# A change to a kernel

A Trainium2 kernel in raw Bass. Each change is traced through the code before it is run; then its result is given, and at the end why.

## The inputs

From the reference program:

~~~python
kernel_name = 'mk_decoder_preln_d1_seqx_r4_6ab490'
~~~

The reference program's inputs, by name, type and shape:

~~~text
x: float32 [8, 256, 512]
ctx_2048: float32 [8, 256, 512]
L0_attn_w_qkv: float32 [1536, 512]
L0_attn_w_out: float32 [512, 512]
L0_xattn_encoding: float32 [2, 1, 1, 512, 16]
L0_xattn_Wq: float32 [256, 256]
L0_xattn_bq: float32 [256]
L0_xattn_Wk: float32 [256, 256]
L0_xattn_bk: float32 [256]
L0_xattn_Wv: float32 [256, 256]
L0_xattn_bv: float32 [256]
L0_xattn_Wm: float32 [256, 256]
L0_xattn_bm: float32 [256]
L0_ffn_Wg: float32 [16, 512]
L0_ffn_W1: float32 [16, 352, 512]
L0_ffn_W3: float32 [16, 352, 512]
L0_ffn_W2: float32 [16, 512, 352]
L0_ffn_Ws1: float32 [704, 512]
L0_ffn_Ws3: float32 [704, 512]
L0_ffn_Ws2: float32 [512, 704]
~~~

## The kernel

This version passes the check below. Parts that the changes do not touch are left out, as marked.

~~~python
import numpy as np
import concourse.bass as bass
from concourse import mybir
from contextlib import ExitStack
P = 128
B, S, D = 8, 256, 512
T = B * S
NT = T // P
H = 16
G = 512
DC = D // P
HD = D // H
CH = S
CC = CH // P
XHD = CH // H
E, GR, EG = 16, 4, 4
TOPK, TOPK_G = 4, 2
SH = 2
EA = E + SH
I = 352
IC = (I + P - 1) // P
IP = IC * P
I_ROWS = [min(P, I - c * P) for c in range(IC)]
EW = 2 * DC * I
WC = EW + IC * D
# ... lines 26 to 28 left out
TILES = 2 * ((MAX_TILES + 1) // 2) + 4
OWNER = 16
CLEARS = 3
CT = -(-TILES // (CLEARS * T // G))
SPARE = TILES - T * TOPK // P
# ... lines 34 to 46 left out
class Chain:
    def __init__(self, engine, sem, per_round=0, turn=0):
        self.engine, self.sem, self.n = engine, sem, 0
# ... lines 50 to 54 left out
    def then_wait(self, instruction):
        self.engine.wait_ge(self.sem, self(instruction))
# ... lines 57 to 63 left out
def layer_norm(nc, name, x_sb, xn, ident, rows=None, source=None, before=lambda block: None, after=lambda block: None):
    with ExitStack() as ctx:
        sb = lambda n, s, d: ctx.enter_context(nc.sbuf_tensor(f"{name}_{n}", s, d))
        sem = lambda n: ctx.enter_context(nc.semaphore(f"{name}_{n}"))
# ... lines 68 to 72 left out
        pair = sb("pair", [P, 4, 2, D], F16)
# ... lines 74 to 78 left out
        block = ctx.enter_context(nc.Block())
        @block.sync
        def _(sp):
            if source is not None:
                for q in range(4):
                    sp.dma_start(x_sb[:, 4 * q:4 * q + 4, :],
                                 source[4 * q:4 * q + 4].rearrange("t p d -> p t d")).then_inc(loaded[q], 16)
        before(block)
        @block.vector
        def _(dve):
# ... lines 89 to 97 left out
            nc.vector.tensor_scalar(std[:, :], moments[:, :, 1], EPS, None, ALU.add).then_inc(moments_ready, 1)
            dve.wait_ge(std_ready, 1)
            link.then_wait(nc.vector.reciprocal(rstd[:, :], std[:, :]))
            def normalise(t):
                if t >= 4:
                    dve.wait_ge(low_ready, t - 3)
                nc.vector.tensor_scalar(norm[:, t % 4, :], x_sb[:, t, :], moments[:, t, 0:1], rstd[:, t:t + 1],
                                        ALU.subtract, ALU.mult).then_inc(norm_ready, 1)
            def keep_rows(t):
                dve.wait_ge(low_ready, t + 1)
                nc.vector.tensor_copy(rows[:, t, :, :], pair[:, t % 4, :, :]).then_inc(row_kept, 1)
            normalise(0)
            normalise(1)
            for t in range(NT):
# ... lines 112 to 114 left out
                nc.vector.tensor_tensor(pair[:, t % 4, 1, :], norm[:, t % 4, :], pair[:, t % 4, 0, :],
                                        ALU.subtract).then_inc(low_ready, 1)
# ... lines 117 to 121 left out
        def _(act):
            act.wait_ge(moments_ready, 1)
            nc.scalar.activation(std[:, :], std[:, :], ACT.Sqrt).then_inc(std_ready, 1)
            def keep(t):
                act.wait_ge(turn_ready, t + 1)
                nc.scalar.activation(
                    xn[:, :, :, t * P:(t + 1) * P].rearrange("p h c n -> p (h c) n"),
                    turned[:, t % 4, :, :, :].rearrange("p h c n -> p (h c) n"), ACT.Copy).then_inc(stored, 1)
            for t in range(NT):
                act.wait_ge(norm_ready, t + 1)
                if t >= 4:
                    act.wait_ge(turn_ready, t - 3)
                    if rows is not None:
                        act.wait_ge(row_kept, t - 3)
                nc.scalar.activation(pair[:, t % 4, 0, :], norm[:, t % 4, :], ACT.Copy).then_inc(high_ready, 1)
                if t >= 2:
                    keep(t - 2)
            keep(NT - 2)
            keep(NT - 1)
        @block.tensor
        def _(pe):
            for t in range(NT):
                pe.wait_ge(low_ready, t + 1)
                if t >= 4:
                    pe.wait_ge(stored, t - 3)
                for h in range(2):
                    for c in range(DC):
                        last = nc.tensor.transpose(turned[:, t % 4, h, c, :],
                                                   pair[:, t % 4, h, c * P:(c + 1) * P], ident[:, :])
                last.then_inc(turn_ready, 1)
        after(block)
class WeightSplit:
# ... lines 154 to 159 left out
    def __call__(self, jobs, block=None):
# ... lines 161 to 167 left out
    def programs(self, block, jobs, arrived, done):
        nc, loaded, high_ready, low_ready = self.nc, self.loaded, self.high_ready, self.low_ready
        @block.sync
        def _(sp):
            for n, (dram, raw, _pair) in enumerate(jobs):
                sp.dma_start(raw, dram).then_inc(loaded[n], 16)
        @block.scalar
        def _(act):
            for n, (_dram, raw, pair) in enumerate(jobs):
                act.wait_ge(loaded[n], arrived[n])
                nc.scalar.activation(pair[0], raw, ACT.Copy).then_inc(high_ready, 1)
        @block.gpsimd
        def _(pool):
            for n, (_dram, raw, pair) in enumerate(jobs):
                pool.wait_ge(high_ready, done + n + 1)
                nc.gpsimd.tensor_tensor(pair[1], raw, pair[0], ALU.subtract).then_inc(low_ready, 1)
def self_attention(nc, split, x_sb, ident, x_dram, wqkv_dram, wout_dram, slot_rows, slot_outs, cleared):
    SCALE = float(HD) ** -0.5
    with ExitStack() as ctx:
        sb = lambda n, s, d: ctx.enter_context(nc.sbuf_tensor(f"sa_{n}", s, d))
        pb = lambda n, s, d: ctx.enter_context(nc.psum_tensor(f"sa_{n}", s, d))
        sem = lambda n: ctx.enter_context(nc.semaphore(f"sa_{n}"))
        w = sb("w", [P, 2, DC, 3 * D], F16)
        wo = sb("wo", [P, 2, DC, D], F16)
        xn = sb("xn", [P, 2, DC, T], F16)
# ... lines 193 to 197 left out
        with ExitStack() as raws:
            raw = raws.enter_context(nc.sbuf_tensor("sa_raw", [P, DC, 3 * D], F32))
            rawo = raws.enter_context(nc.sbuf_tensor("sa_rawo", [P, DC, D], F32))
            jobs = [(wqkv_dram.rearrange("(c p) e -> p c e", p=P)[:, c], raw[:, c, :],
# ... lines 202 to 235 left out
            def _(pool):
                nc.gpsimd.memset(mask4[:, :, :], 0.0).then_inc(made, 1)
                nc.gpsimd.memset(mask2[:, :, :, :], 0.0).then_inc(made, 1)
                nc.gpsimd.memset(maskt[:, :, :], 0.0).then_inc(made, 1)
                nc.gpsimd.memset(identb[:, :], 0.0).then_inc(made, 1)
                nc.gpsimd.memset(ones[:, :], 1.0).then_inc(made_f, 1)
                nc.gpsimd.memset(zeros[:, :], 0.0).then_inc(made_f, 1)
                pool.wait_ge(made, 4)
                nc.gpsimd.affine_select(out=mask4[:, :, :], in_=mask4[:, :, :], compare_op=ALU.is_ge, fill=MASKED,
                                        base=0, pattern=[[0, 4], [-1, P]], channel_multiplier=1).then_inc(made_f, 1)
                nc.gpsimd.affine_select(out=mask2[:, :, 1, :], in_=mask2[:, :, 1, :], compare_op=ALU.is_ge, fill=MASKED,
                                        base=0, pattern=[[0, 2], [-1, P]], channel_multiplier=1).then_inc(made_f, 1)
                nc.gpsimd.affine_select(out=maskt[:, 0:3:2, :], in_=maskt[:, 0:3:2, :], compare_op=ALU.is_ge, fill=MASKED,
                                        base=0, pattern=[[0, 2], [1, P]], channel_multiplier=-1).then_inc(made_f, 1)
                nc.gpsimd.affine_select(out=identb[:, :], in_=identb[:, :], compare_op=ALU.not_equal, fill=1.0,
                                        base=0, pattern=[[-1, P]], channel_multiplier=1).then_inc(made_f, 1)
            @block.vector
            def _(dve):
                nc.vector.memset(ks[PB:PR, :, :], 1.0).then_inc(made_f, 1)
        block = ctx.enter_context(nc.Block())
# ... lines 256 to 339 left out
        def _(dve):
            dve.sem_inc(proj_free, 2)
            dve.sem_inc(norm_done, 1)
            with dve.Fori(0, T // G) as g:
                link = Chain(dve, dve_chain, DVE_LINKS, g)
                for u in range(2 * DC):
                    dve.wait_ge(high_ready, 2 * DC * g + u + 1)
                    nc.vector.tensor_tensor(qk[:, 1, u, :], proj[:, u % 2, :], qk[:, 0, u, :],
                                            ALU.subtract).then_inc(proj_free, 1)
# ... lines 349 to 365 left out
                link.then_wait(nc.vector.tensor_scalar(nmf[:, :, :], mx[:, :, :], -1.0, M_CLAMP, ALU.mult, ALU.min))
                nc.vector.tensor_scalar(nm[:, :, :], nmf[:, :, :], -M_CLAMP, None, ALU.max).then_inc(neg_ready, 1)
                for hq in range(4):
# ... lines 369 to 375 left out
                    nc.vector.tensor_tensor(yf[:, hq % 2, :], values, rden[:, :], ALU.mult).then_inc(norm_done, 1)
                for t in range(4):
                    dve.wait_ge(proj_done, UNITS * g + 12 + t + 1)
                    nc.vector.tensor_tensor(x_sb[:, 4 * g + t, :], proj[:, t % 2, :], x_sb[:, 4 * g + t, :],
                                            ALU.add).then_inc(proj_free, 1)
                assert link.n == DVE_LINKS
        @block.scalar
        def _(act):
            with act.Fori(0, T // G) as g:
                for u in range(2 * DC):
                    act.wait_ge(proj_done, UNITS * g + u + 1)
                    nc.scalar.activation(qk[:, 0, u, :], proj[:, u % 2, :], ACT.Copy).then_inc(high_ready, 1)
                act.wait_ge(mt_done, g + 1)
                nc.scalar.activation(mt[:, :], pv[0:H, 0:G // 2].bitcast(F16), ACT.Copy).then_inc(mt_ready, 1)
                def high(hq):
                    act.wait_ge(norm_done, 4 * g + hq + 2)
                    nc.scalar.activation(yt[:, 0, hq, :], yf[:, hq % 2, :], ACT.Copy).then_inc(y_high, 1)
                for p in range(PAIRS):
                    act.wait_ge(st_done, PAIRS * g + p + 1)
                    if p >= 4:
                        act.wait_ge(pv_done, 8 * g + p // 2 - 1)
                    nc.scalar.activation(pt[:, p % 4, :, 0:3 * P], sc[:, 2 * (p % 2):2 * (p % 2) + 2, 0:3 * P],
                                         ACT.Exp, scale=SCALE).then_inc(exp_done, 1)
                    if p % 4 == 3 and p > 3:
                        high(p // 4 - 1)
                high(3)
        @block.gpsimd
        def _(pool):
            with pool.Fori(0, T // G) as g:
                for hq in range(4):
                    pool.wait_ge(y_high, 4 * g + hq + 1)
                    nc.gpsimd.tensor_tensor(yt[:, 1, hq, :], yf[:, hq % 2, :], yt[:, 0, hq, :],
                                            ALU.subtract).then_inc(y_low, 1)
            pool.wait_ge(cleared, 16 * (CLEARS + 1) * T // G)
        @block.sync
        def _(sp):
            with sp.Fori(0, T // G) as g:
# ... lines 413 to 426 left out
                ).then_inc(cleared, 16)
                for k in range(CLEARS):
                    zero(slot_rows[bass.ds((g * CLEARS + k) * CT * P, CT * P)], zeros[:, :])
                share = SPARE // (T // G)
# ... lines 431 to 433 left out
def row_moments(nc, name, x_sb, mean, rstd):
    with ExitStack() as ctx:
        sb = lambda n, s, d: ctx.enter_context(nc.sbuf_tensor(f"{name}_{n}", s, d))
        sem = lambda n: ctx.enter_context(nc.semaphore(f"{name}_{n}"))
# ... lines 438 to 441 left out
        block = ctx.enter_context(nc.Block())
        @block.vector
        def _(dve):
            link = Chain(dve, dve_chain)
            for t in range(NT):
                link(nc.vector.bn_stats(stats[:, t, :], x_sb[:, t, :]))
            dve.wait_ge(dve_chain, NT)
            for t in range(NT):
                link(nc.vector.bn_aggr(moments[:, t, :], stats[:, t, :]))
            dve.wait_ge(dve_chain, 2 * NT)
            nc.vector.tensor_scalar(std[:, :], moments[:, :, 1], EPS, None, ALU.add).then_inc(moments_ready, 1)
            link(nc.vector.tensor_copy(mean[:, :], moments[:, :, 0]))
            dve.wait_ge(std_ready, 1)
            nc.vector.reciprocal(rstd[:, :], std[:, :])
        @block.scalar
        def _(act):
            act.wait_ge(moments_ready, 1)
            nc.scalar.activation(std[:, :], std[:, :], ACT.Sqrt).then_inc(std_ready, 1)
def cross_attention(nc, split, x_sb, ctx_dram, enc_dram, w_dram, b_dram, bv_dram, wm_dram, bm_dram, we_dram, we_pairs):
# ... lines 461 to 467 left out
    with ExitStack() as ctx:
        sb = lambda n, s, d: ctx.enter_context(nc.sbuf_tensor(f"ca_{n}", s, d))
        pb = lambda n, s, d: ctx.enter_context(nc.psum_tensor(f"ca_{n}", s, d))
        sem = lambda n: ctx.enter_context(nc.semaphore(f"ca_{n}"))
        w = sb("w", [P, 2, 3, CC, CH], F16)
        wm = sb("wm", [P, 2, 4, CH], F16)
        with ExitStack() as raws:
            raw = raws.enter_context(nc.sbuf_tensor("ca_raw", [P, 3, CC, CH], F32))
            rawm = raws.enter_context(nc.sbuf_tensor("ca_rawm", [P, 4, CH], F32))
            jobs = [(w_dram.rearrange("s (c p) e -> p s c e", p=P), raw[:, :, :, :], (w[:, 0], w[:, 1])),
# ... lines 478 to 483 left out
        xn = sb("xn", [P, 2, CC, G], F16)
# ... lines 485 to 529 left out
        w_loaded, w_stored = [sem(f"w_loaded{k}") for k in range(3)], [sem(f"w_stored{k}") for k in range(2)]
        w_high, w_low = sem("w_high"), sem("w_low")
        PRE_LINKS, DVE_LINKS = 1, 8
        with nc.Block() as block:
            @block.sync
            def _(sp):
                for f in range(2):
                    for j in range(8):
                        sp.dma_start(freq[j * XHD:(j + 1) * XHD, f, :], enc_dram[f]).then_inc(loads, 16)
                sp.dma_start(bqk[:, :], b_dram).then_inc(loads, 16)
                sp.dma_start(bm[:, :], bm_dram).then_inc(loads, 16)
                sp.dma_start(bv[:, :, :].rearrange("p h d -> p (h d)"), bv_dram).then_inc(loads, 16)
                sp.wait_ge(loads, 16 * 19)
            @block.gpsimd
            def _(pool):
                nc.gpsimd.memset(identh[:, :], 0.0).then_inc(made, 1)
                nc.gpsimd.memset(va[:, :, :, :], 1.0).then_inc(signed, 1)
                nc.gpsimd.memset(quot[:, :, :], 0.0).then_inc(signed, 1)
                pool.wait_ge(made, 1)
                nc.gpsimd.affine_select(out=identh[:, :], in_=identh[:, :], compare_op=ALU.not_equal, fill=1.0,
                                        base=0, pattern=[[-1, P]], channel_multiplier=1).then_inc(signed, 1)
                nc.gpsimd.iota(signi[:, :], pattern=[[0, 1]], base=0, channel_multiplier=1).then_inc(made, 1)
            @block.vector
            def _(dve):
                one_pair = float(np.array([1, 1], np.float16).view(np.float32)[0])
                for tile, rows, value in ((qs, PB, 0.0), (ks, PR, one_pair)):
                    nc.vector.memset(tile[4 * XHD:rows, :, :, :].rearrange("p s h n -> p (s h n)").bitcast(F32), value
                                     ).then_inc(signed, 1)
                dve.wait_ge(made, 2)
                nc.vector.tensor_scalar(signi[:, :], signi[:, :], 1, None, ALU.bitwise_and).then_inc(made, 1)
                dve.wait_ge(made, 3)
                nc.vector.tensor_scalar(sign[:, :], signi[:, :], 2.0, -1.0, ALU.mult, ALU.add).then_inc(made, 1)
                dve.wait_ge(made, 4)
                dve.wait_ge(loads, 16 * 19)
                nc.vector.tensor_scalar(freq[:, 1, :], freq[:, 1, :], sign[:, 0:1], None, ALU.mult).then_inc(made, 1)
        block = ctx.enter_context(nc.Block())
# ... lines 566 to 577 left out
        def _(pe):
            def turn(b, s, attend, maxima, projects, _pairs):
# ... lines 580 to 666 left out
        def _(dve):
            dve.sem_inc(turned_out, VR)
            dve.sem_inc(res_done, 2)
            def normalise(j, c):
                nc.vector.tensor_scalar(norm[:, j, :], x_sb[:, 2 * c + j, :], mean[:, bass.ds(2 * c + j, 1)],
                                        rstd[:, bass.ds(2 * c + j, 1)], ALU.subtract, ALU.mult).then_inc(norm_ready, 1)
            for j in range(CC):
                normalise(j, 0)
            def turn(b, s, attend, maxima, projects, pairs):
                c, e, f = b + 1, b + 2, b + 3
                link = Chain(dve, dve_chain, DVE_LINKS, b)
                def swap(u):
# ... lines 679 to 684 left out
                    nc.vector.tensor_tensor(rf[:, :], rf[:, :], freq[:, 1, :], ALU.mult).then_inc(swapped, 1)
                def add(u):
                    dve.wait_ge(swapped, 8 * e + 2 * u + 2)
                    dve.wait_ge(cosed, 4 * e + u + 1)
                    nc.vector.tensor_tensor(tf[:, u, :], tf[:, u, :], rf[:, :], ALU.add).then_inc(rotated, 1)
# ... lines 690 to 729 left out
                if maxima:
                    for kt in range(4):
                        dve.wait_ge(v_done, 4 * c + kt + 1)
                        nc.vector.tensor_tensor(va[:, kt, :, 0:XHD],
                                                proj[:, kt % 2, 0:CH].rearrange("p (h d) -> p h d", h=H), bv[:, :, :],
                                                ALU.add).then_inc(v_out, 1)
                if attend:
                    for oc in range(2):
                        dve.wait_ge(out_done, 2 * b + oc + 1)
                        nc.vector.scalar_tensor_tensor(x_sb[:, 2 * b + oc, :], proj[:, oc, :], bm[:, oc:oc + 1],
                                                       x_sb[:, 2 * b + oc, :], ALU.add, ALU.add).then_inc(res_done, 1)
# ... lines 741 to 743 left out
        def _(act):
            def split_piece(b, m):
                n = PIECES[m % NP][1]
                act.wait_ge(w_loaded[m % 3], 16 * (WP // 3 * b + m // 3 + 1))
                act.wait_ge(w_stored[m % 2], 16 * (WP // 2 * b + m // 2 + 1))
                nc.scalar.activation(wpair[:, m % 2, 0, 0:n], wraw[:, m % 3, 0:n], ACT.Copy).then_inc(w_high, 1)
            def x_high_part(j, c):
                act.wait_ge(norm_ready, 2 * c + j + 1)
                nc.scalar.activation(xn[:, 0, j, :], norm[:, j, :], ACT.Copy).then_inc(x_high, 1)
# ... lines 753 to 762 left out
            def turn(b, s, attend, maxima, projects, pairs):
# ... lines 764 to 803 left out
        def _(pool):
            def c_low_part(f, parity):
                pool.wait_ge(c_high, f + 1)
                nc.gpsimd.tensor_tensor(cx[:, parity, 1, :, :], rawc[:, :, :], cx[:, parity, 0, :, :],
                                        ALU.subtract).then_inc(c_low, 1)
            def x_low_part(j, f):
                pool.wait_ge(x_high, 2 * f + j + 1)
                nc.gpsimd.tensor_tensor(xn[:, 1, j, :], norm[:, j, :], xn[:, 0, j, :], ALU.subtract).then_inc(x_low, 1)
# ... lines 812 to 815 left out
            def turn(b, s, attend, maxima, projects, pairs):
                e, f = b + 2, b + 3
                def y_low_part(hq):
                    pool.wait_ge(y_high, 4 * b + hq + 1)
                    nc.gpsimd.tensor_tensor(yt[:, 1, hq, :], yf[:, hq % 2, :], yt[:, 0, hq, :],
                                            ALU.subtract).then_inc(y_low, 1)
                for qd in range(QUADS):
                    if attend and qd % 4 == 1 and qd > 4:
                        y_low_part(qd // 4 - 1)
                    if attend and qd >= FIRST_PIECE:
# ... lines 826 to 828 left out
                        nc.gpsimd.tensor_tensor(wpair[:, m % 2, 1, 0:n], wraw[:, m % 3, 0:n],
                                                wpair[:, m % 2, 0, 0:n], ALU.subtract).then_inc(w_low, 1)
                    if projects and qd in SWAP:
                        u = SWAP[qd]
                        pool.wait_ge(swapped, 8 * e + 2 * u + 1)
                        nc.gpsimd.tensor_tensor(tf[:, u, :], tf[:, u, :], freq[:, 0, :], ALU.mult).then_inc(cosed, 1)
                    if projects and qd in LOW:
                        u = LOW[qd]
                        pool.wait_ge(high_ready, 4 * e + u + 1)
                        nc.gpsimd.tensor_tensor(qk[:, 1, u, :], tf[:, u, :], qk[:, 0, u, :],
                                                ALU.subtract).then_inc(low_ready, 1)
# ... lines 840 to 848 left out
        def _(sp):
# ... lines 850 to 852 left out
            def load_piece(b, m):
                at, n = PIECES[m % NP]
                sp.dma_start(wraw[:, m % 3, 0:n], we_dram[2 * b + m // NP, :, at:at + n]).then_inc(w_loaded[m % 3], 16)
# ... lines 856 to 862 left out
            def turn(b, s, attend, maxima, projects, pairs):
# ... lines 864 to 897 left out
            all_turns(sp, turn)
            for k in range(2):
                sp.wait_ge(w_stored[k], 16 * (WP // 2 * B + 1))
                sp.wait_ge(w_loaded[k], 16 * (WP // 3 * B + 1))
# ... lines 902 to 907 stand in the diff
        sb = lambda n, s, d: ctx.enter_context(nc.sbuf_tensor(f"{name}_{n}", s, d))
        pb = lambda n, s, d: ctx.enter_context(nc.psum_tensor(f"{name}_{n}", s, d))
        pair = sb("pair", [P, 2, WC], F16)
        halves = [(0, EW), (EW, WC)]
        with nc.sbuf_tensor(f"{name}_raw", [P, WC], F32) as raw:
            beside([(we_dram[expert, :, a:b], raw[:, a:b], (pair[:, 0, a:b], pair[:, 1, a:b])) for a, b in halves])
        self.up = pair[:, :, 0:EW].rearrange("p h (c j i) -> p h c j i", c=DC, j=2)
        self.down = pair[:, :, EW:WC].rearrange("p h (c d) -> p h c d", c=IC)
        self.gate = sb("gate", [P, 2, G], F32)
        self.lin = sb("lin", [P, 2, G], F32)
        self.hf = sb("hf", [P, 2, G], F32)
# ... lines 919 to 929 stand in the diff
            pe.sem_inc(self.lin_done, 2)
        def hidden(g):
            for c in range(IC):
                n, rows = g * IC + c, I_ROWS[c]
                pe.wait_ge(self.lin_done, self.units + n + 1)
                for j in range(2):
                    last = split_product(nc, self.ab[0:rows, n % 2, j, :],
                                         lambda a, d: self.up[:, a, d, j, c * P:c * P + rows],
                                         lambda b, d: self.xn[:, b, d, g * G:(g + 1) * G], DC)
                last.then_inc(self.ab_done, 1)
        hidden(0)
        for g in range(self.ROUNDS):
# ... lines 942 to 948 stand in the diff
                    pe.wait_ge(self.added, self.tiles + n - 1)
                split_product(nc, self.yp[:, n % 2, :],
                              lambda a, c: self.ht[0:I_ROWS[c], g % 2, a, c, t * P:(t + 1) * P],
                              lambda b, c: self.down[0:I_ROWS[c], b, c, :], IC).then_inc(self.y_done, 1)
    def scalar(self, act):
        nc = self.nc
        for n in range(self.HIDDEN):
# ... lines 956 to 980 stand in the diff
                                     ALU.add).then_inc(self.added, 1)
def route_and_share(nc, split, sems, ident, x_sb, xn, rows, route, wg_dram, we_dram, slot_rows, cleared):
    with ExitStack() as ctx:
        sb = lambda n, s, d: ctx.enter_context(nc.sbuf_tensor(f"ro_{n}", s, d))
        pb = lambda n, s, d: ctx.enter_context(nc.psum_tensor(f"ro_{n}", s, d))
        sem = lambda n: ctx.enter_context(nc.semaphore(f"ro_{n}"))
        raw = sb("raw", [P, DC, E], F32)
# ... lines 988 to 991 left out
        shared = SharedExpert(nc, ctx, "sh0", E, xn, we_dram, sems, 0, normalise)
# ... lines 993 to 1001 left out
        before = sb("before", [P, E, E], BF16)
# ... lines 1003 to 1009 left out
        tiles = sb("tiles", [P, E], F32)
        ends = sb("ends", [P, E], F32)
        base = sb("base", [P, E], F32)
        ones = sb("ones", [P, E], F32)
        slot1 = sb("slot1", [P, NT, E], F32)
        top = sb("top", [P, NT, 8], F32)
        hit = sb("hit", [P, NT, E], F32)
        tile_no = sb("tile_no", [1, TILES], F32)
        passed = sb("passed", [1, TILES, E], F32)
        owner = sb("owner", [1, TILES], F32)
        packed = sb("packed", [1, TILES], F32)
        made, logits_ready, shifted, exped, chain = (
            sem("made"), sem("logits_ready"), sem("shifted"), sem("exped"), sem("chain"))
        masks_ready, placed, routed, sent = sem("masks_ready"), sem("placed"), sem("routed"), sem("sent")
        block = ctx.enter_context(nc.Block())
        @block.gpsimd
        def _(pool):
            nc.gpsimd.memset(before[:, :, :], 1.0).then_inc(made, 1)
            nc.gpsimd.memset(earlier[:, :], 1.0).then_inc(made, 1)
            nc.gpsimd.memset(every[:, :], 1.0).then_inc(made, 1)
            nc.gpsimd.iota(tile_no[:, :], pattern=[[1, TILES]], base=0, channel_multiplier=0,
                           allow_small_or_imprecise_dtypes=True).then_inc(made, 1)
            pool.wait_ge(made, 4)
            nc.gpsimd.affine_select(out=before[:, :, :], in_=before[:, :, :], compare_op=ALU.is_gt, fill=0.0,
                                    base=0, pattern=[[1, E], [-1, E]], channel_multiplier=0).then_inc(made, 1)
# ... lines 1035 to 1053 stand in the diff
            for t in range(NT):
                last = split_product(nc, logits[:, t, :], lambda a, c: xn[:, a, c, t * P:(t + 1) * P],
                                     lambda b, c: wg[:, b, c, :], DC)
            last.then_inc(logits_ready, 1)
            def between(g):
                if g != 0:
                    return
                pe.wait_ge(masks_ready, 1)
                flat = chosen16[:, :, :].rearrange("p t e -> p (t e)")
                nc.tensor.matmul(places[:, 0, :, :].rearrange("p t e -> p (t e)"), earlier[:, :], flat,
                                 start=True, stop=True)
                nc.tensor.matmul(places[:, 1, :, :].rearrange("p t e -> p (t e)"), every[:, :], flat,
                                 start=True, stop=True).then_inc(placed, 1)
            shared.tensor(pe, between)
        @block.vector
        def _(dve):
# ... lines 1070 to 1075 left out
            nc.vector.tensor_tensor(lg[:, :, :], logits[:, :, :], bc, ALU.subtract).then_inc(shifted, 1)
# ... lines 1077 to 1114 left out
            step(nc.vector.tensor_scalar(base[:, :], base[:, :], float(P), 1.0, ALU.mult, ALU.add))
            step(nc.vector.tensor_tensor(slot1[:, :, :], places[:, 0, :, :], tile_base[:, 0:NT, :], ALU.add))
            step(nc.vector.tensor_tensor(slot1[:, :, :], slot1[:, :, :],
                                         base[:, :].rearrange("p (o e) -> p o e", o=1).to_broadcast([P, NT, E]), ALU.add))
            step(nc.vector.tensor_tensor(slot1[:, :, :], slot1[:, :, :], chosen[:, :, :], ALU.mult))
            for t in range(NT):
                link(nc.vector.max(top[:, t, :], slot1[:, t, :]))
# ... lines 1122 to 1127 stand in the diff
                step(nc.vector.tensor_tensor(hit[:, :, :], slot1[:, :, :], tk, ALU.is_equal))
                step(nc.vector.tensor_tensor(hit[:, :, :], hit[:, :, :], s[:, :, :], ALU.mult))
                step(nc.vector.reduce_sum(route["weight"][:, :, k], hit[:, :, :], AX.X))
            step(nc.vector.tensor_copy(route["ends"][:, :], ends[0:1, :]))
            step(nc.vector.tensor_tensor(
                passed[:, :, :], tile_no[:, :].rearrange("p (t o) -> p t o", o=1).to_broadcast([1, TILES, E]),
                ends[0:1, :].rearrange("p (o e) -> p o e", o=1).to_broadcast([1, TILES, E]), ALU.is_ge))
            step(nc.vector.reduce_sum(owner[:, :], passed[:, :, :], AX.X))
            step(nc.vector.tensor_scalar(owner[:, :], owner[:, :], float(E - 1), None, ALU.min))
            step(nc.vector.scalar_tensor_tensor(packed[:, 0:TILES - 2], owner[:, 2:TILES], float(OWNER),
                                                owner[:, 1:TILES - 1], ALU.mult, ALU.add))
            step(nc.vector.scalar_tensor_tensor(packed[:, 0:TILES - 2], packed[:, 0:TILES - 2], float(OWNER),
                                                owner[:, 0:TILES - 2], ALU.mult, ALU.add))
# ... lines 1141 to 1154 stand in the diff
        sem = lambda n: ctx.enter_context(nc.semaphore(f"re_{n}"))
        w = sb("w", [P, 2, 2, WC], F16)
        up = w[:, :, :, 0:EW].rearrange("p s h (c j i) -> p s h c j i", c=DC, j=2)
        down = w[:, :, :, EW:WC].rearrange("p s h (c d) -> p s h c d", c=IC)
        xr = sb("xr", [P, 2, 2 * D], F16)
        xt = sb("xt", [P, 2, 2 * DC, P], F16)
        gate = sb("gate", [P, 2, I], F32)
        hf = sb("hf", [P, 2, I], F32)
        hp = sb("hp", [P, 2, 2, I], F16)
        ht = sb("ht", [P, 2, 2 * IC, P], F16)
        ys = sb("ys", [P, 2, D], F32)
        waited = sb("waited", [P, 4], F32)
        ab = pb("ab", [P, 2, 2, G], F32)
# ... lines 1168 to 1174 stand in the diff
        h_high, h_low, h_turned, ht_ready, y_done, ys_ready, clean = (
            sem("h_high"), sem("h_low"), sem("h_turned"), sem("ht_ready"), sem("y_done"), sem("ys_ready"), sem("clean"))
        block = ctx.enter_context(nc.Block())
        def turns(engine):
            return engine.value_load(route["pairs"][0:1, 0:1], min_val=1, max_val=(TILES - 4) // 2)
        @block.sync
        def _(sp):
            def load(e, slot):
                sp.dma_start(w[:, slot, :, :], we_pairs[e]).then_inc(w_loaded, 16)
# ... lines 1184 to 1189 stand in the diff
                    done = sp.value_load(route["ends"][0:1, bass.ds(2 * i + k - 2, 1)], min_val=0, max_val=TILES)
# ... lines 1191 to 1196 stand in the diff
            pe.sem_inc(h_ready, 1)
            def turn_rows(s, bank_free, arrived):
                pe.wait_ge(x_loaded[s], arrived)
                if bank_free is not None:
                    pe.wait_ge(xt_ready, bank_free)
                for c in range(2 * DC):
                    last = nc.tensor.transpose(xt_ps[:, c, :], xr[:, s, c * P:(c + 1) * P], ident[:, :])
                last.then_inc(x_turned, 1)
            def hidden(s, slot, arrived, tile):
                pe.wait_ge(w_loaded, arrived)
# ... lines 1207 to 1212 left out
                last.then_inc(ab_done, 1)
            def turn_hidden(s, tile):
                pe.wait_ge(h_low, tile + 1)
# ... lines 1216 to 1221 left out
            def output(s, slot, tile):
# ... lines 1223 to 1227 left out
                ).then_inc(y_done, 1)
# ... lines 1229 to 1235 left out
            pe.wait_ge(w_loaded, arrival_of(owners, 0))
# ... lines 1237 to 1241 left out
            last.then_inc(ab_done, 1)
# ... lines 1243 to 1254 left out
        def _(act):
# ... lines 1256 to 1267 left out
            with act.Fori(0, n) as i:
                for s in range(2):
                    tile = 2 * i + s
                    act.wait_ge(ab_done, tile + 1)
                    nc.scalar.activation(gate[:, s, :], ab[:, s, 0, 0:I], ACT.Silu).then_inc(gate_ready, 1)
                    act.wait_ge(h_ready, tile + 2)
                    nc.scalar.activation(hp[:, s, 0, :], hf[:, s, :], ACT.Copy).then_inc(h_high, 1)
# ... lines 1275 to 1280 left out
        def _(dve):
# ... lines 1282 to 1287 left out
            with dve.Fori(0, n) as i:
                for s in range(2):
                    tile = 2 * i + s
                    dve.wait_ge(gate_ready, tile + 1)
                    nc.vector.tensor_tensor(hf[:, s, :], ab[:, s, 1, 0:I], gate[:, s, :], ALU.mult).then_inc(h_ready, 1)
                    dve.wait_ge(h_high, tile + 1)
                    nc.vector.tensor_tensor(hp[:, s, 1, :], hf[:, s, :], hp[:, s, 0, :], ALU.subtract).then_inc(h_low, 1)
                    dve.wait_ge(h_turned, tile + 1)
                    dve.wait_ge(y_done, tile + 1)
                    nc.vector.tensor_copy(ht[:, s, :, :], ht_ps[:, 0:2 * IC, :]).then_inc(ht_ready, 1)
                    dve.wait_ge(y_done, tile + 3)
                    dve.wait_ge(y_stored[s], 16 * i + 16)
                    nc.vector.tensor_copy(ys[:, s, :], yp[:, s, :]).then_inc(ys_ready, 1)
            for s in range(2):
                dve.wait_ge(y_stored[s], 16 * n + 16)
# ... lines 1303 to 1314 stand in the diff
        fetches = [(t, k) for t in range(NT) for k in range(TOPK)]
# ... lines 1316 to 1334 stand in the diff
        @block.scalar
        def _(act):
# ... lines 1337 to 1355 stand in the diff
                sp.wait_ge(used, TOPK * (t + 4))
                sp.wait_ge(shared.added, shared.tiles + t + 4)
                sp.dma_start(out_dram[t:t + 4].rearrange("t p d -> p t d"), x_sb[:, t:t + 4, :]).then_inc(stored, 16)
            sp.wait_ge(stored, 16 * (NT // 4))
def decoder_block(nc, a):
    with ExitStack() as ctx:
        sb = lambda n, s, d: ctx.enter_context(nc.sbuf_tensor(n, s, d))
        x_sb = sb("x_sb", [P, NT, D], F32)
        ident = sb("ident", [P, P], F16)
        made = ctx.enter_context(nc.semaphore("ident_made"))
        split = WeightSplit(nc, ctx)
        cleared = ctx.enter_context(nc.semaphore("cleared"))
        we_pairs = nc.dram_tensor("we_pairs", (E, P, 2, WC), F16).ap()
        slot_rows = nc.dram_tensor("slot_rows", (TILES * P, 2 * D), F16).ap()
        slot_outs = nc.dram_tensor("slot_outs", (TILES * P, D), F32).ap()
        with nc.Block() as block:
            @block.gpsimd
            def _(pool):
                nc.gpsimd.memset(ident[:, :], 0.0).then_inc(made, 1)
                pool.wait_ge(made, 1)
                nc.gpsimd.affine_select(out=ident[:, :], in_=ident[:, :], compare_op=ALU.not_equal, fill=1.0,
                                        base=0, pattern=[[-1, P]], channel_multiplier=1).then_inc(made, 1)
        self_attention(nc, split, x_sb, ident, a["x"], a["wqkv"], a["wout"], slot_rows, slot_outs, cleared)
        cross_attention(nc, split, x_sb, a["ctx"], a["enc"], a["wx"], a["bx"], a["bv"], a["wm"], a["bm"], a["we"], we_pairs)
        with ExitStack() as ffn:
            sf = lambda n, s, d: ffn.enter_context(nc.sbuf_tensor(n, s, d))
            xn = sf("fx_xn", [P, 2, DC, T], F16)
            sems = SharedExpert.semaphores(nc, ffn)
            route = {
                "index": sf("fx_index", [P, NT, TOPK], I32),
                "weight": sf("fx_weight", [P, NT, TOPK], F32),
                "owners": sf("fx_owners", [1, TILES], I32),
                "ends": sf("fx_ends", [1, E], I32),
                "pairs": sf("fx_pairs", [1, 1], I32),
# ... lines 1390 to 1397 stand in the diff
    pad = lambda m, axis: np.concatenate(
        [m, np.zeros([IP - I if n == axis else s for n, s in enumerate(m.shape)], m.dtype)], axis)
    wx = np.stack([heads(get(f"L0_xattn_W{s}")).T for s in "qkv"])
    bx = np.concatenate([heads(get(f"L0_xattn_b{s}")).reshape(CC, P) for s in "qk"]).T
    wm = np.zeros((4, P, CH), np.float32)
    wm.reshape(4, 4, 2, XHD, CH)[:, :, 0] = heads(get("L0_xattn_Wm").T).reshape(4, 4, XHD, CH)
    both = lambda routed, shared: np.concatenate([routed, shared.reshape(SH, I, D)])
# ... lines 1405 to 1435 left out
~~~

## The check

Each version is built for the chip and then run in the instruction-level simulator with its race detector on. The run must end, and the outputs must be finite and agree with the reference within bounds. A version can fail by a data race, a semaphore race, a deadlock, NaN or inf, wrong values, a read of memory that it has not written, or a refusal by the build. The simulator fills memory that was never written with NaN and refuses most reads of bytes that still belong to an earlier tile. The race detector takes semaphore waits and drains, with what follows from them, as order. Queue order serves between TensorE's matmuls and transposes, except in the row-tile case below; on another engine it does not order a compute instruction's write after an earlier compute instruction's read, whatever the distance. It also counts as data races, when nothing orders them, two engines on one PSUM bank and 32-partition quadrant, reads included; two matmuls from different row tiles of one tiling mode into one bank and quadrant; and two Pool instructions in which different Q7 cores both read or both write the same 16 partitions, the cores being counted from each operand's start partition. A wait on an engine's compute instruction covers its earlier compute instructions. Most reads of SBUF or PSUM bytes last written under another tensor's name are refused, padding included.

## Change 1, to the kernel above

~~~diff
--- before.py
+++ after.py
@@ -902,6 +902,7 @@
 class SharedExpert:
     ROUNDS = T // G
     HIDDEN = T // G * IC
+    BY_POOL = 2 * IC
     def __init__(self, nc, ctx, name, expert, xn, we_dram, sems, turn, beside):
         self.nc, self.xn, self.turn = nc, xn, turn
         self.units, self.tiles = turn * self.HIDDEN, turn * NT
@@ -919,11 +920,24 @@
         self.ht = sb("ht", [P, 2, 2, IC, G], F16)
         self.ab = pb("ab", [P, 2, 2, G], F32)
         self.yp = pb("yp", [P, 2, D], F32)
-        self.ab_done, self.lin_done, self.h_done, self.h_high, self.h_low, self.y_done, self.added = sems
+        (self.ab_done, self.lin_done, self.h_high, self.y_done, self.added, self.pool_product, self.pool_low,
+         self.dve_product, self.dve_low) = sems
+        self.by_pool = 0 if turn else self.BY_POOL
     @staticmethod
     def semaphores(nc, ctx):
         return [ctx.enter_context(nc.semaphore(f"sh_{n}"))
-                for n in ("ab_done", "lin_done", "h_done", "h_high", "h_low", "y_done", "added")]
+                for n in ("ab_done", "lin_done", "h_high", "y_done", "added", "pool_product", "pool_low",
+                          "dve_product", "dve_low")]
+    def wait_product(self, engine, n):
+        if n < self.by_pool:
+            engine.wait_ge(self.pool_product, n + 1)
+        else:
+            engine.wait_ge(self.dve_product, self.units + n + 1 - self.BY_POOL)
+    def wait_low(self, engine, n):
+        if n < self.by_pool:
+            engine.wait_ge(self.pool_low, n + 1)
+        else:
+            engine.wait_ge(self.dve_low, self.units + n + 1 - self.BY_POOL)
     def tensor(self, pe, between=lambda g: None):
         nc = self.nc
         if self.turn == 0:
@@ -942,7 +956,7 @@
             if g + 1 < self.ROUNDS:
                 hidden(g + 1)
             between(g)
-            pe.wait_ge(self.h_low, self.units + (g + 1) * IC)
+            self.wait_low(pe, g * IC + IC - 1)
             for t in range(4):
                 n = 4 * g + t
                 if n >= 2:
@@ -956,25 +970,26 @@
             g, c, rows, k = n // IC, n % IC, I_ROWS[n % IC], n % 2
             act.wait_ge(self.ab_done, self.units + n + 1)
             if n >= 2:
-                act.wait_ge(self.h_done, self.units + n - 1)
+                self.wait_product(act, n - 2)
             nc.scalar.activation(self.gate[0:rows, k, :], self.ab[0:rows, k, 0, :], ACT.Silu)
             nc.scalar.activation(self.lin[0:rows, k, :], self.ab[0:rows, k, 1, :], ACT.Copy).then_inc(self.lin_done, 1)
-            act.wait_ge(self.h_done, self.units + n + 1)
+            self.wait_product(act, n)
             if g >= 2:
                 act.wait_ge(self.y_done, self.tiles + 4 * (g - 1))
             nc.scalar.activation(self.ht[0:rows, g % 2, 0, c, :], self.hf[0:rows, k, :], ACT.Copy
                                  ).then_inc(self.h_high, 1)
-    def gpsimd(self, pool, between):
-        nc = self.nc
-        for n in range(self.HIDDEN):
-            g, c, rows, k = n // IC, n % IC, I_ROWS[n % IC], n % 2
-            pool.wait_ge(self.lin_done, self.units + n + 3)
-            nc.gpsimd.tensor_tensor(self.hf[0:rows, k, :], self.gate[0:rows, k, :], self.lin[0:rows, k, :],
-                                    ALU.mult).then_inc(self.h_done, 1)
-            pool.wait_ge(self.h_high, self.units + n + 1)
-            nc.gpsimd.tensor_tensor(self.ht[0:rows, g % 2, 1, c, :], self.hf[0:rows, k, :],
-                                    self.ht[0:rows, g % 2, 0, c, :], ALU.subtract).then_inc(self.h_low, 1)
-            between(n)
+    def product(self, engine, compute, n):
+        rows, k = I_ROWS[n % IC], n % 2
+        engine.wait_ge(self.lin_done, self.units + n + 3)
+        if n >= 2:
+            self.wait_low(engine, n - 2)
+        compute.tensor_tensor(self.hf[0:rows, k, :], self.gate[0:rows, k, :], self.lin[0:rows, k, :],
+                              ALU.mult).then_inc(self.pool_product if n < self.by_pool else self.dve_product, 1)
+    def low_part(self, engine, compute, n):
+        g, c, rows, k = n // IC, n % IC, I_ROWS[n % IC], n % 2
+        engine.wait_ge(self.h_high, self.units + n + 1)
+        compute.tensor_tensor(self.ht[0:rows, g % 2, 1, c, :], self.hf[0:rows, k, :],
+                              self.ht[0:rows, g % 2, 0, c, :], ALU.subtract).then_inc(self.pool_low if n < self.by_pool else self.dve_low, 1)
     def add(self, dve, x_sb, tile):
         dve.wait_ge(self.y_done, self.tiles + tile + 1)
         self.nc.vector.tensor_tensor(x_sb[:, tile, :], self.yp[:, tile % 2, :], x_sb[:, tile, :],
@@ -1035,19 +1050,14 @@
             nc.gpsimd.affine_select(out=earlier[:, :], in_=earlier[:, :], compare_op=ALU.is_gt, fill=0.0,
                                     base=0, pattern=[[1, P]], channel_multiplier=-1).then_inc(made, 1)
             sends = [(t, k) for t in range(NT) for k in range(TOPK)]
-            FIRST = 5
-            def between(n):
-                if n < FIRST:
-                    return
-                if n == FIRST:
-                    pool.wait_ge(routed, 1)
-                    pool.wait_ge(cleared, 16 * (CLEARS + 1) * T // G)
-                share = -(-len(sends) // (SharedExpert.HIDDEN - FIRST))
-                for t, k in sends[(n - FIRST) * share:(n - FIRST + 1) * share]:
-                    nc.gpsimd.indirect_dma_start(
-                        out=slot_rows, out_offset=bass.IndirectOffsetOnAxis(ap=route["index"][:, t, k:k + 1], axis=0),
-                        in_=rows[:, t, :, :].rearrange("p h d -> p (h d)"), in_offset=None).then_inc(sent, 16)
-            shared.gpsimd(pool, between)
+            for n in range(shared.by_pool):
+                shared.product(pool, nc.gpsimd, n)
+                shared.low_part(pool, nc.gpsimd, n)
+            pool.wait_ge(routed, 1)
+            for t, k in sends:
+                nc.gpsimd.indirect_dma_start(
+                    out=slot_rows, out_offset=bass.IndirectOffsetOnAxis(ap=route["index"][:, t, k:k + 1], axis=0),
+                    in_=rows[:, t, :, :].rearrange("p h d -> p (h d)"), in_offset=None).then_inc(sent, 16)
             pool.wait_ge(sent, 16 * len(sends))
         @block.tensor
         def _(pe):
@@ -1122,6 +1132,8 @@
             dve.wait_ge(chain, link.n)
             step(nc.vector.tensor_scalar(route["index"][:, :, :], top[:, :, 0:TOPK], -1.0, None, ALU.add))
             nc.vector.memset(hit[:, :, :], 0.0).then_inc(routed, 1)
+            for t in range(4):
+                shared.add(dve, x_sb, t)
             dve.wait_ge(routed, 1)
             for k in range(TOPK):
                 tk = top[:, :, k:k + 1].to_broadcast([P, NT, E])
@@ -1141,14 +1153,18 @@
             step(nc.vector.tensor_copy(route["owners"][:, 0:TILES - 2], packed[:, 0:TILES - 2]))
             step(nc.vector.tensor_scalar(route["pairs"][:, :], ends[0:1, E - 1:E], 1.0, None, ALU.add))
             step(nc.vector.tensor_scalar(route["pairs"][:, :], route["pairs"][:, :], 1, None, ALU.arith_shift_right))
-            for t in range(NT):
-                shared.add(dve, x_sb, t)
+            for g in range(1, shared.ROUNDS):
+                for n in range(g * IC + IC, min(g * IC + 2 * IC, shared.HIDDEN)):
+                    shared.product(dve, nc.vector, n)
+                    shared.low_part(dve, nc.vector, n)
+                for t in range(4 * g, 4 * g + 4):
+                    shared.add(dve, x_sb, t)
         @block.scalar
         def _(act):
             act.wait_ge(shifted, 1)
             nc.scalar.activation(s[:, :, :], lg[:, :, :], ACT.Exp).then_inc(exped, 1)
             shared.scalar(act)
-def routed_experts(nc, ident, route, we_pairs, slot_rows, slot_outs):
+def routed_experts(nc, ident, route, we_pairs, slot_rows, slot_outs, jobs):
     with ExitStack() as ctx:
         sb = lambda n, s, d: ctx.enter_context(nc.sbuf_tensor(f"re_{n}", s, d))
         pb = lambda n, s, d: ctx.enter_context(nc.psum_tensor(f"re_{n}", s, d))
@@ -1168,7 +1184,7 @@
         xt_ps = pb("xt_ps", [P, 2 * DC, P], F16)
         ht_ps = pb("ht_ps", [P, 2 * DC, P], F16)
         yp = pb("yp", [P, 2, D], F32)
-        w_loaded = sem("w_loaded")
+        w_loaded, jobs_loaded, jobs_done = sem("w_loaded"), sem("jobs_loaded"), sem("jobs_done")
         x_loaded, y_stored = [sem("x_loaded0"), sem("x_loaded1")], [sem("y_stored0"), sem("y_stored1")]
         x_turned, xt_ready, ab_done, gate_ready, h_ready = (
             sem("x_turned"), sem("xt_ready"), sem("ab_done"), sem("gate_ready"), sem("h_ready"))
@@ -1184,6 +1200,8 @@
             load(0, 0)
             sp.wait_ge(w_loaded, 16)
             load(1, 1)
+            for dram, raw, _pair in jobs:
+                sp.dma_start(raw, dram).then_inc(jobs_loaded, 16)
             with sp.Fori(1, E // 2) as i:
                 for k in range(2):
                     sp.wait_ge(w_loaded, 32 * i + 16 * k)
@@ -1191,6 +1209,13 @@
                     sp.wait_ge(y_done, done + 2)
                     load(2 * i + k, k)
             sp.wait_ge(w_loaded, 16 * E)
+        @block.gpsimd
+        def _(pool):
+            pool.wait_ge(jobs_loaded, 16 * len(jobs))
+            for n, (_dram, raw, pair) in enumerate(jobs):
+                nc.gpsimd.tensor_copy(pair[0], raw).then_inc(jobs_done, 1)
+                pool.wait_ge(jobs_done, n + 1)
+                nc.gpsimd.tensor_tensor(pair[1], raw, pair[0], ALU.subtract)
         @block.tensor
         def _(pe):
             pe.sem_inc(y_done, 2)
@@ -1303,12 +1328,12 @@
                 nc.vector.memset(waited[:, 2 * s:2 * s + 1], 0.0)
                 dve.wait_ge(x_loaded[s], 16 * n + 32)
                 nc.vector.memset(waited[:, 2 * s + 1:2 * s + 2], 0.0)
-def combine_and_share(nc, split, sems, x_sb, xn, route, we_dram, slot_outs, out_dram):
-    RING = 4
+def combine_and_share(nc, sems, x_sb, xn, route, we_dram, slot_outs, out_dram, routed):
+    RING = 8
     with ExitStack() as ctx:
         sb = lambda n, s, d: ctx.enter_context(nc.sbuf_tensor(f"co_{n}", s, d))
         sem = lambda n: ctx.enter_context(nc.semaphore(f"co_{n}"))
-        shared = SharedExpert(nc, ctx, "sh1", E + 1, xn, we_dram, sems, 1, split)
+        shared = SharedExpert(nc, ctx, "sh1", E + 1, xn, we_dram, sems, 1, routed)
         yg = sb("yg", [P, RING, D], F32)
         fetched = [sem(f"fetched{r}") for r in range(RING)]
         used, ready, stored = sem("used"), sem("ready"), sem("stored")
@@ -1316,19 +1341,13 @@
         block = ctx.enter_context(nc.Block())
         @block.gpsimd
         def _(pool):
-            def fetch(m):
-                t, k = fetches[m]
+            for m, (t, k) in enumerate(fetches):
                 if m >= RING:
                     pool.wait_ge(used, m - RING + 1)
                 nc.gpsimd.indirect_dma_start(
                     out=yg[:, m % RING, :], out_offset=None, in_=slot_outs,
                     in_offset=bass.IndirectOffsetOnAxis(ap=route["index"][:, t, k:k + 1], axis=0)
                 ).then_inc(fetched[m % RING], 16)
-            def between(n):
-                share = -(-len(fetches) // SharedExpert.HIDDEN)
-                for m in range(n * share, min((n + 1) * share, len(fetches))):
-                    fetch(m)
-            shared.gpsimd(pool, between)
         @block.tensor
         def _(pe):
             shared.tensor(pe)
@@ -1337,19 +1356,27 @@
             shared.scalar(act)
         @block.vector
         def _(dve):
-            def combine(t):
-                for k in range(TOPK):
-                    m = TOPK * t + k
+            def combine(count):
+                for m in order[:count]:
+                    t, k = fetches[m]
                     dve.wait_ge(fetched[m % RING], 16 * (m // RING + 1))
                     nc.vector.scalar_tensor_tensor(x_sb[:, t, :], yg[:, m % RING, :], route["weight"][:, t, k:k + 1],
                                                    x_sb[:, t, :], ALU.mult, ALU.add).then_inc(used, 1)
                     dve.wait_ge(used, m + 1)
-            for t in range(4):
-                combine(t)
-            for t in range(NT):
-                shared.add(dve, x_sb, t)
-                if t + 4 < NT:
-                    combine(t + 4)
+                del order[:count]
+            order = list(range(len(fetches)))
+            for g in range(shared.ROUNDS + 1):
+                for n in range(g * IC, min(g * IC + IC, shared.HIDDEN)):
+                    shared.product(dve, nc.vector, n)
+                    combine(3)
+                    shared.low_part(dve, nc.vector, n)
+                    combine(2)
+                if g >= 1:
+                    for t in range(4 * g - 4, 4 * g):
+                        dve.wait_ge(used, len(fetches) - len(order))
+                        shared.add(dve, x_sb, t)
+                        dve.wait_ge(shared.added, shared.tiles + t + 1)
+            combine(len(order))
         @block.sync
         def _(sp):
             for t in range(0, NT, 4):
@@ -1390,8 +1417,8 @@
             }
             with nc.sbuf_tensor("fx_rows", [P, NT, 2, D], F16) as rows:
                 route_and_share(nc, split, sems, ident, x_sb, xn, rows, route, a["wg"], a["we"], slot_rows, cleared)
-            routed_experts(nc, ident, route, we_pairs, slot_rows, slot_outs)
-            combine_and_share(nc, split, sems, x_sb, xn, route, a["we"], slot_outs, a["out"])
+            combine_and_share(nc, sems, x_sb, xn, route, a["we"], slot_outs, a["out"],
+                              lambda jobs: routed_experts(nc, ident, route, we_pairs, slot_rows, slot_outs, jobs))
 def laid_out(inputs):
     get = lambda k: np.asarray(inputs[k])
     heads = lambda m: m.reshape(XHD, H, *m.shape[1:]).swapaxes(0, 1).reshape(CH, *m.shape[1:])
~~~

### Trace

1. The hunks in order.
- `BY_POOL = 2 * IC`: IC = 3, so 6.
- `__init__`, `semaphores`, `wait_product`, `wait_low`: `h_done` and `h_low` become `pool_product`, `pool_low`, `dve_product`, `dve_low`.
- `tensor` and `scalar`: waits go through the helpers.
- `gpsimd` is split into `product` and `low_part` over `hf`, `gate`, `lin`, `ht`.
- Route Pool: units 0..5, then 64 sends; the `cleared` wait is gone.
- Route DVE: adds 0..3 move after `routed`; units 6..11 and adds 4..15 come at the end.
- `routed_experts`: takes `jobs`, gains SP loads, a Pool program and two semaphores.
- `combine_and_share`: RING 8, Pool only fetches, DVE does all 12 units, combines and adds.
- `decoder_block`: routed experts run inside the second expert's constructor.

2. Semaphore values. T = 2048, so ROUNDS = 4 and HIDDEN = 12. In turn 0, n = 0..5 wait for `pool_product` 1..6. For n = 6 the wait is 0+6+1-6 = 1 on `dve_product`, and for n = 11 it is 6. In turn 1 `by_pool` is 0 and `units` is 12, so n = 0 waits for 7, one above the 6 left by turn 0, and n = 11 waits for 18. The low counters follow the same numbers. Each counter is raised by one engine only. `lin_done` ends turn 0 at 2+12 = 14; turn 1's first product waits for 15. The counts agree.

3. Who does which unit in turn 0? `range(g * IC + IC, min(g * IC + 2 * IC, shared.HIDDEN))` gives 6..8 for g = 1, 9..11 for g = 2, none for g = 3. With Pool's 0..5 that is all twelve, once each.

4. Can turn 0 lock at the start? PE runs hidden(0) and hidden(1). Unit 5 needs `lin_done` 6, which is ACT's unit 3, which needs product 1 from Pool, and Pool waits for nothing of DVE's in units 0..5. PE then waits `masks_ready`, which DVE's routing chain raises before it needs `places`. After `placed`, DVE reaches `routed`, then add 0, which waits `y_done` 1; PE has `pool_low` 3 from Pool. Tile 2 needs `added` 1, which add 0 gives. Adds 0..3 therefore finish.

5. Middle of turn 0. PE hidden(2): unit 8 needs `lin_done` 9, ACT's unit 6, which needs product 4 (Pool). DVE product 6 waits `lin_done` 9 and `pool_low` 5. Its low part waits `h_high` 7, and ACT there waits `y_done` 4, already reached. PE meanwhile issues tiles 4 and 5 (`added` 3 and 4) and stops tile 6 on `added` 5; DVE finishes unit 8 without more tiles, then adds 4..7. Hidden(3) follows tile 7; unit 11 needs ACT's unit 9, which needs product 7 only. The high parts of units 9..11 need `y_done` 8, present after tile 7. At g = 3 only adds 12..15 remain, with `dve_low` 6 reached. No cycle in the last trip either.

6. Is `hf[k]` overwritten while still read? Its readers are ACT's high part and the low part of n-2. `product` now has `self.wait_low(engine, n - 2)`, and that low part was issued after `h_high` n-1. At the handover, n = 6 waits `pool_low` 5 and n = 7 waits 6, so Pool's reads are ordered before DVE's writes. The low part reads its own engine's product after `h_high` n+1, which ACT raised only after `wait_product(act, n)`. Both directions are ordered by semaphores.

7. `gate` and `lin`: ACT rewrites slot k after product n-2. `ht[g % 2]`: ACT waits `y_done` 4(g-1), i.e. rounds through g-2, and the low part follows `h_high`. PE's wait for unit 3g+2 covers the two earlier low parts of the same engine, since rounds 0,1 are wholly Pool's and 2,3 wholly DVE's. The banks of `ab` and `yp` keep their waits on `lin_done` and `added`.

8. Does dropping the `cleared` wait leave the sends unordered against the zeroing of `slot_rows`? Self-attention's Pool program ends with `pool.wait_ge(cleared, 16 * (CLEARS + 1) * T // G)`, 256, before any send on that same engine. Four trips of three slot clears and one more give 256 as far as printed; the body of the fourth is left out. That wait orders them. The sends also need `route["index"]`: its `step` completes before the memset that raises `routed`.

9. The 64 sends are back to back; earlier they came ten at a time without waits for completion, so no wait is lost. `sent` reaches 1024 before `rows` is released.

10. Jobs in `routed_experts`. SP loads both halves of `raw` into `jobs_loaded`; Pool waits 32, the full count of both, so the shared semaphore is safe. `tensor_copy` F32 to F16 in SBUF is ordinary Pool work, with no PSUM operand. The subtraction waits `jobs_done` n+1. Halves are disjoint columns, all operands start at partition 0. The last subtraction has no increment; is it ordered before PE reads `pair`, or ACT writes `gate` over the freed `raw`? It is the same position as `nc.vector.reciprocal(rstd[:, :], std[:, :])` at the end of `row_moments`, also without an increment and read in a later Block, so the end of the Block must supply the order. SP's loads complete before Pool's wait passes.

11. Space. Pair 17408 and raw 17408, routed tensors about 58.6 KB, `x_sb` and `xn` 65536, all far below 208 KiB. PSUM: `routed_experts` uses 4+1+1+2 = 8 banks; the second expert's `pb` calls come after `beside` returns and its stack has closed, so they do not collide. `sh0`'s banks are released when `route_and_share` ends.

12. Combine. Fetch m waits `used` m-7, meaning combine m-8 has finished with that slot; one DMA per `fetched` semaphore is in flight. m = 8 waits `used` 1; combine 8 waits 32 on `fetched[0]`. Combines number 12·5 = 60 in the loop and 4 after. `del order[:count]` mutates the list without rebinding it, so the closure holds. Every combine is followed by a wait on `used`, every add by one on `added`, so updates of one `x_sb` tile are ordered.

13. Can turn 1 lock? DVE does units 0..2, then 3..5 before adds 0..3. PE's unit 5 needs ACT's unit 3, hence product 1: present. Tile 2 waits `added` 17, given after unit 5's low part, which needs no tile. Adds 0..3 release hidden(2), then units 6..8; ACT's `y_done` 20 is present. Hidden(3) follows tile 7, tiles 8..11 need only `dve_low` of unit 8, and g = 4 adds 12..15. Pool's fetches depend on `used` alone, in order, so a combine never waits for a later one.

14. Output stores: t = 0 waits `used` 16 and `added` 20; t = 12 waits 64 and 32. Combines and adds go in tile order, so these counts cover the four tiles.

15. Weighing. No step leads to a fault. The riskiest new access is DVE's write of `hf` at the handover from Pool, closed by `self.wait_low(engine, n - 2)`. The remaining risk lies in unseen lines of `routed_experts` and in the unmarked last Pool subtraction. The forecast is that the kernel passes.

Verdict before the run: it passes the check (chance of passing: 87 in 100).

### Result

The version passed the check.

## Why change 1 passed

A near version failed with a semaphore race:

~~~text
SemaphoreRace: DVE (I-11895) increments semaphore 193:sh_h_low from 6 to 7 and is not ordered after PE (I-11522)'s wait for it >= 6, which can be met by Pool (I-10864) (incremented it to 6) and also by this update: on hardware the wait may pass after either.
~~~

From that version to this one (the hunks that bear on the fault; 4 others are left out):

~~~diff
--- before.py
+++ after.py
@@ -920,9 +921,22 @@
         self.ab = pb("ab", [P, 2, 2, G], F32)
         self.yp = pb("yp", [P, 2, D], F32)
-        self.ab_done, self.lin_done, self.h_done, self.h_high, self.h_low, self.y_done, self.added = sems
+        (self.ab_done, self.lin_done, self.h_high, self.y_done, self.added, self.pool_product, self.pool_low,
+         self.dve_product, self.dve_low) = sems
+        self.by_pool = 0 if turn else self.BY_POOL
     @staticmethod
     def semaphores(nc, ctx):
         return [ctx.enter_context(nc.semaphore(f"sh_{n}"))
-                for n in ("ab_done", "lin_done", "h_done", "h_high", "h_low", "y_done", "added")]
+                for n in ("ab_done", "lin_done", "h_high", "y_done", "added", "pool_product", "pool_low",
+                          "dve_product", "dve_low")]
+    def wait_product(self, engine, n):
+        if n < self.by_pool:
+            engine.wait_ge(self.pool_product, n + 1)
+        else:
+            engine.wait_ge(self.dve_product, self.units + n + 1 - self.BY_POOL)
+    def wait_low(self, engine, n):
+        if n < self.by_pool:
+            engine.wait_ge(self.pool_low, n + 1)
+        else:
+            engine.wait_ge(self.dve_low, self.units + n + 1 - self.BY_POOL)
     def tensor(self, pe, between=lambda g: None):
         nc = self.nc
@@ -943,5 +957,5 @@
                 hidden(g + 1)
             between(g)
-            pe.wait_ge(self.h_low, self.units + (g + 1) * IC)
+            self.wait_low(pe, g * IC + IC - 1)
             for t in range(4):
                 n = 4 * g + t
@@ -969,12 +983,12 @@
         engine.wait_ge(self.lin_done, self.units + n + 3)
         if n >= 2:
-            engine.wait_ge(self.h_low, self.units + n - 1)
+            self.wait_low(engine, n - 2)
         compute.tensor_tensor(self.hf[0:rows, k, :], self.gate[0:rows, k, :], self.lin[0:rows, k, :],
-                              ALU.mult).then_inc(self.h_done, 1)
+                              ALU.mult).then_inc(self.pool_product if n < self.by_pool else self.dve_product, 1)
     def low_part(self, engine, compute, n):
         g, c, rows, k = n // IC, n % IC, I_ROWS[n % IC], n % 2
         engine.wait_ge(self.h_high, self.units + n + 1)
         compute.tensor_tensor(self.ht[0:rows, g % 2, 1, c, :], self.hf[0:rows, k, :],
-                              self.ht[0:rows, g % 2, 0, c, :], ALU.subtract).then_inc(self.h_low, 1)
+                              self.ht[0:rows, g % 2, 0, c, :], ALU.subtract).then_inc(self.pool_low if n < self.by_pool else self.dve_low, 1)
     def add(self, dve, x_sb, tile):
         dve.wait_ge(self.y_done, self.tiles + tile + 1)
~~~

The fragile place is turn 0's handover from Pool (units 0..5) to DVE (units 6..11). PE must not read unit 5's part of `ht` before Pool's low part of unit 5 is complete.

The near version counted both engines on one `h_low`. Its `pe.wait_ge(self.h_low, self.units + (g + 1) * IC)` gives 6 at g = 1. Pool makes the sixth increment, and DVE's low part of unit 6 makes the seventh. The message names this: DVE takes `sh_h_low` from 6 to 7, unordered after PE's wait for 6.

Nothing in the code bars it. On `h_low`, DVE's product 6 waited only for `self.units + n - 1` = 5 (its other wait, `lin_done` 9, does not need Pool's low part of unit 5), and ACT's high part of unit 6 waits for that product and `y_done` 4. DVE's increment could thus arrive before Pool's sixth, and PE could pass with unit 5's low part unwritten.

The passing version increments `self.pool_low if n < self.by_pool else self.dve_low`, and PE calls `self.wait_low(pe, g * IC + IC - 1)`. At g = 1 this is `pool_low` >= 6, which only Pool's unit 5 can meet. At g = 2 it is `dve_low` >= 3, DVE's alone. The product counters are split likewise.

The deciding rule is that a wait must not be satisfiable by an increment that it did not count and that is ordered neither after the wait nor after the increments that it counted.

On a chip. No chip run of this version is shown, and a pass in the simulator leaves that open.

The trace in hindsight. The forecast was right. Step 2 decided it: "Each counter is raised by one engine only." It did not say what a shared counter would allow at PE's wait for unit 5, and step 15 named the `hf` handover as riskiest instead.

Step 5 is false at "which needs product 7 only": ACT reaches unit 9 after `wait_product` for unit 8, so product 8 too.

Step 13 is false at "tiles 8..11 need only `dve_low` of unit 8": they also wait for `added` 23 to 26.

Step 10 guessed that the Block's end orders the unmarked Pool subtraction; the pass settles that for the checker. Step 8 leaned on a left-out loop body.

To carry over. When work counted on one semaphore is divided between two engines, check for each threshold at the handover whether the second engine's increment can arrive before the first engine's last one. If it can, give each engine its own counter.
